# A change to a kernel

A Trainium2 kernel in Tile for eight cores. Each change is traced through the code before it is run; then its result is given, and at the end why.

## The inputs

From the reference program:

~~~python
kernel_name = 'mk_decoder_preln_d1_seqx_r8_06e241'
~~~

The reference program's inputs, by name, type and shape, before any split over the cores:

~~~text
x: bfloat16 [32, 64, 256]
ctx_1024: bfloat16 [32, 64, 128]
L0_attn_Wq: bfloat16 [256, 2048]
L0_attn_Wk: bfloat16 [256, 2048]
L0_attn_Wv: bfloat16 [256, 2048]
L0_attn_Ww: bfloat16 [256, 2048]
L0_attn_cq: bfloat16 [2048, 4]
L0_attn_ck: bfloat16 [2048, 4]
L0_attn_cv: bfloat16 [2048, 4]
L0_attn_Wf1: bfloat16 [256, 128]
L0_attn_Wf2: bfloat16 [128, 2048]
L0_attn_Wb: bfloat16 [256, 16]
L0_attn_Wg1: bfloat16 [256, 128]
L0_attn_Wg2: bfloat16 [128, 2048]
L0_attn_bg2: bfloat16 [2048]
L0_attn_norm_w: bfloat16 [128]
L0_attn_Wo: bfloat16 [2048, 256]
L0_xattn_Wq: bfloat16 [256, 2048]
L0_xattn_Wk: bfloat16 [128, 2048]
L0_xattn_Wv: bfloat16 [128, 2048]
L0_xattn_Wo: bfloat16 [2048, 256]
L0_xattn_gq: bfloat16 [128]
L0_xattn_gk: bfloat16 [128]
L0_ffn_gate_w: bfloat16 [8, 256]
L0_ffn_expert_w: bfloat16 [8, 256, 256]
L0_ffn_expert_b: bfloat16 [8, 256]
~~~

## The kernel

This version passes the check below. Lines that stand in the diff are not repeated here, as marked.

~~~python
from contextlib import ExitStack
import ml_dtypes
import numpy as np
from concourse import mybir
import concourse.bass as bass
from concourse.kernels.custom_comms.mesh import tile_mesh_allgather_device
BF = mybir.dt.bfloat16
F16 = mybir.dt.float16
F32 = mybir.dt.float32
F32R = mybir.dt.float32r
U16 = mybir.dt.uint16
ACT = mybir.ActivationFunctionType
ALU = mybir.AluOpType
AX = mybir.AxisListType
CAP = 1.0e30
SCALE = 128 ** -0.5
def input_shard_spec():
    c = ("core_a", "core_b", "hbm")
    return {"x": (c, None, None), "ctx_1024": (c, None, None)}
def _consts():
    idx = np.arange(128)
    b, s = idx // 64, idx % 64
    ch = s // 32
    same = (b[:, None] == b[None, :]) & (ch[:, None] == ch[None, :])
    ident = np.eye(128)
    m1 = np.where(same, np.where(idx[:, None] <= idx[None, :], 0.5, -0.5), 0.0)
    rb, rh, rs = idx // 64, (idx % 64) // 32, idx % 32
    base = np.where(
        b[:, None] == rb[None, :],
        np.where(s[:, None] >= 32, -0.5, np.where(s[:, None] > rs[None, :], -1.0, 0.0)),
        0.0,
    )
    sel = (b[:, None] == rb[None, :]) & (s[:, None] == rs[None, :])
    mask1 = (same & (idx[:, None] <= idx[None, :])) * 1.0
    ch_, cb_ = idx // 64, (idx % 64) // 32
    mask2 = ((rh[:, None] == ch_[None, :]) & (rb[:, None] == cb_[None, :])) * 1.0
    a = (rh[None, :] == 0) * 1.0
    cat = np.concatenate(
        [ident, m1, base * a, base * (1 - a), sel * a, sel * (1 - a), np.ones((128, 128))], axis=1
    ).astype(ml_dtypes.bfloat16)
    f = np.concatenate([np.eye(128), mask1 * (SCALE / 4), mask2 * (SCALE / 4), np.full((128, 32), -0.5)], axis=1).astype(np.float32)
    pm = np.concatenate([np.tile(mask1, (1, 4)), np.tile(mask2, (1, 2))], axis=1).astype(np.uint16)
    return cat, pm, f
def kernel(tc, ins, outs):
    nc = tc.nc
    V, S, G, T = nc.vector, nc.scalar, nc.gpsimd, nc.tensor
    out = outs[0]
    cat, pm, fc = _consts()
    cat_d = nc.inline_tensor(cat, name="kc_cat")
    pm_d = nc.inline_tensor(pm, name="kc_pm")
    fc_d = nc.inline_tensor(fc, name="kc_f")
# ... lines 52 to 62 stand in the diff
            return wp.tile(shape, dt, name=name, tag=tag or name)
        last_ln = [None]
        def act(o, i, f, **kw):
            ins_ = S.activation(o, i, f, **kw)
            if f in (ACT.Exp, ACT.Tanh):
                tc.add_manual_dep(ins_.ins, last_ln[0].ins.name,
                                  mybir.DependencyInfo(mybir.DependencyClass.NoSync, mybir.DependencyReason.DATA), reason="table order")
            return ins_
        S.preload_act_table_set("natural_log_exp_and_others")
        xs = P([128, 2, 256], BF, "xs")
        nc.sync.dma_start(out=xs[:], in_=ins["x"][:, :, :].rearrange("b s d -> (b s) d").rearrange("(a p) d -> p a d", p=128))
        cst = P([128, 896], BF, "cst")
        nc.scalar.dma_start(out=cst[:], in_=cat_d[:, :])
        ident, m1, m2a, m2b, sela, selb, ones = [cst[:, i * 128:(i + 1) * 128] for i in range(7)]
        def ld2(key, n, name):
            t = P([128, 2, n], BF, name)
            nc.sync.dma_start(out=t[:], in_=ins[key][:, :].rearrange("(a p) n -> p a n", p=128))
            return t
        wf1 = ld2("L0_attn_Wf1", 128, "wf1")
        wf2 = [W([128, 512], BF, "wf2") for _ in range(4)]
        for c in range(2):
            nc.sync.dma_start(out=wf2[c][:], in_=ins["L0_attn_Wf2"][:, c * 512:(c + 1) * 512])
        cr = P([16, 3, 512], BF, "cr")
        for i, k in enumerate(("cv", "ck", "cq")):
            nc.scalar.dma_start(out=cr[:, i, :], in_=ins["L0_attn_" + k][:, :].rearrange("(h p) i -> h (p i)", p=128))
        br = P([16, 128], BF, "br")
        nc.scalar.dma_start(out=br[:], in_=ins["L0_attn_bg2"][:].rearrange("(h p) -> h p", p=128))
        wq = [{k: W([128, 2, 512], BF, "W" + k) for k in "wkqv"} for _ in range(4)]
        def loadW(r):
            for k in "wkqv":
                nc.sync.dma_start(out=wq[r][k][:], in_=ins["L0_attn_W" + k][:, r * 512:(r + 1) * 512].rearrange("(a p) n -> p a n", p=128))
        loadW(0)
        for c in range(2, 4):
            nc.sync.dma_start(out=wf2[c][:], in_=ins["L0_attn_Wf2"][:, c * 512:(c + 1) * 512])
        wg1 = ld2("L0_attn_Wg1", 128, "wg1")
        wb = ld2("L0_attn_Wb", 16, "wb")
        wg2 = [W([128, 512], BF, "wg2") for _ in range(4)]
        nc.sync.dma_start(out=wg2[0][:], in_=ins["L0_attn_Wg2"][:, 0:512])
        fcs = P([128, 416], F32, "fcs")
        nc.sync.dma_start(out=fcs[:], in_=fc_d[:, :])
        eyef, mk1, mk2, mhalf = fcs[:, 0:128], fcs[:, 128:256], fcs[:, 256:384], fcs[:, 384:416]
        pmk = P([128, 768], U16, "pmk")
        nc.sync.dma_start(out=pmk[:], in_=pm_d[:, :])
        vr = P([3, 128], BF, "vr")
        for i, k in enumerate(("L0_attn_norm_w", "L0_xattn_gq", "L0_xattn_gk")):
            nc.sync.dma_start(out=vr[i:i + 1, :], in_=ins[k][:].rearrange("(a p) -> a p", a=1))
        for r in range(1, 4):
            loadW(r)
            nc.sync.dma_start(out=wg2[r][:], in_=ins["L0_attn_Wg2"][:, r * 512:(r + 1) * 512])
        wo = P([128, 16, 256], BF, "wo")
        nc.sync.dma_start(out=wo[:], in_=ins["L0_attn_Wo"][:, :].rearrange("(h p) n -> p h n", p=128))
        cx = P([128, 2, 128], BF, "cx")
        nc.sync.dma_start(out=cx[:], in_=ins["ctx_1024"][:, :, :].rearrange("b s d -> (b s) d").rearrange("(a p) d -> p a d", p=128))
        xwkv = P([128, 2, 2048], BF, "xwkv")
        nc.sync.dma_start(out=xwkv[:, 0], in_=ins["L0_xattn_Wk"][:, :])
        nc.sync.dma_start(out=xwkv[:, 1], in_=ins["L0_xattn_Wv"][:, :])
        xwk, xwv = xwkv[:, 0], xwkv[:, 1]
        xwq = []
        for c, k in enumerate("wkqv"):
            t = W([128, 2, 512], BF, "xwq", "W" + k)
            nc.sync.dma_start(out=t[:], in_=ins["L0_xattn_Wq"][:, c * 512:(c + 1) * 512].rearrange("(a p) n -> p a n", p=128))
            xwq.append(t)
        xwo = P([128, 16, 256], BF, "xwo")
        nc.sync.dma_start(out=xwo[:], in_=ins["L0_xattn_Wo"][:, :].rearrange("(h p) n -> p h n", p=128))
        eb = P([8, 256], BF, "eb")
        nc.sync.dma_start(out=eb[:], in_=ins["L0_ffn_expert_b"][:, :])
        gw8 = P([8, 256], BF, "gw8")
        nc.sync.dma_start(out=gw8[:], in_=ins["L0_ffn_gate_w"][:, :])
        one = P([128, 1], F32, "one")
        V.memset(one[:], 1.0)
        def layernorm(src, dst, a, tag):
            s6 = W([128, 6], F32, "s6" + tag)
            mv = W([128, 2], F32, "mv" + tag)
            V.bn_stats(s6[:], src)
            V.bn_aggr(mv[:], s6[:])
            V.tensor_scalar(mv[:, 1:2], mv[:, 1:2], 1e-5, None, op0=ALU.add)
# ... lines 139 to 145 stand in the diff
        id16 = P([128, 128], F16, "id16")
        V.tensor_copy(id16[:], ident)
        hT = P([128, 2, 256], F16, "hT")
        for a in range(2):
            hn = W([128, 256], F16, "hn")
# ... lines 151 to 157 stand in the diff
            V.tensor_copy(d[:], p[:, 0:256])
            return d
        f1T = rank1(wf1, "f1T")
        l = P([128, 2, 2048], F16, "l")
# ... lines 162 to 168 stand in the diff
                V.tensor_scalar(u[:], u[:], 1.0e19, None, op0=ALU.min)
# ... lines 170 to 182 stand in the diff
        V.tensor_scalar(bgh[:], pv_[:, 0:16], 0.5, None, op0=ALU.mult)
        nrm = P([128, 4], F32, "nrm")
        V.tensor_copy(nrm[:, 0:3], pv_[:, 16:19])
# ... lines 186 to 192 stand in the diff
        beta = P([128, 2, 16], F32, "beta")
        bv = beta[:].rearrange("p a h -> p (a h)")
        act(bv, pb[:, 0:32], ACT.Tanh, scale=0.5)
        V.tensor_scalar(bv, bv, 0.5, 0.5, op0=ALU.mult, op1=ALU.add)
        pads = []
        for i in range(4):
            t = P([128, 2, 4, 68], F16, f"pad{i}")
            V.memset(t[:], 0.0)
            pads.append(t)
        npad = [0]
        c1 = P([128, 2, 16], F32, "c1")
        c1b = P([128, 2, 16], F16, "c1b")
        c2 = P([128, 2, 8], F32, "c2")
        rd = {}
        CW = {"w": "cv", "v": "cv", "q": "cq", "k": "ck"}
        def conv_round(r):
            qk = {k: W([128, 4, 256], F16, "c" + k) for k in "wkqv"}
# ... lines 210 to 274 stand in the diff
            r2 = P([128, 4, 128], F16, f"r2m{i}")
            r1 = P([128, 4, 128], F16, f"r1m{i}")
            V.memset(a2[:].bitcast(F32), 0.0)
            V.memset(r2[:], 0.0)
            V.memset(r1[:], 0.0)
            zp.append((a2, r2, r1))
        acc1 = ps2.tile([128, 2, 256], F32, name="acc1", tag="acc")
        nz = [0]
        def half2(ap):
# ... lines 284 to 295 stand in the diff
            G.tensor_tensor(mc1[:], mk1.unsqueeze(1).to_broadcast([128, 4, 128]), c1[:, a, hs].unsqueeze(2).to_broadcast([128, 4, 128]), op=ALU.mult)
            mc2 = W([128, 2, 128], F32, "mc2")
            c2b = c2[:, a, r * 2:r * 2 + 2].unsqueeze(2).to_broadcast([128, 2, 128])
            G.tensor_tensor(mc2[:], mk2.unsqueeze(1).to_broadcast([128, 2, 128]), c2b, op=ALU.mult)
            lh = l[:, a, sl].rearrange("p (g j m) -> p g j m", g=2, j=2)
            px = pt("px")
            T.matmul(px[:], m1, l[:, a, sl], start=True, stop=True)
# ... lines 303 to 308 stand in the diff
            pA = pt("pA")
            for h in range(4):
                T.matmul(pA[:, h * 128:(h + 1) * 128], qk["k"][:, h, tok], qk["q"][:, h, tok], start=True, stop=True)
            ex = W([128, 2, 512], F32, "ex")
            act(ex[:, 0, :], px[:], ACT.Exp)
# ... lines 314 to 319 stand in the diff
            for g in range(2):
                T.transpose(pw[:, 512 + g * 128:640 + g * 128], pair0("w", g), id16[:])
# ... lines 322 to 331 stand in the diff
                T.matmul(o, A1[:, h * 128:(h + 1) * 128], E[:, h * 128:(h + 1) * 128], start=True, stop=False)
# ... lines 333 to 350 stand in the diff
            for g in range(2):
                T.transpose(pv[:, 512 + g * 128:640 + g * 128], pair0("v", g), id16[:])
            v1 = W([128, 4, 128], F16, "v1")
# ... lines 354 to 359 stand in the diff
            for h in range(4):
# ... lines 361 to 366 stand in the diff
            pR2 = pt("pR2")
            for g in range(2):
                T.matmul(pR2[:, g * 128:(g + 1) * 128], ET[:, 512 + g * 128:640 + g * 128], half2(PT[:, 2 * g:2 * g + 2, :]), start=True, stop=True)
# ... lines 370 to 375 stand in the diff
                T.matmul(o, r1m[:, h, :], v1[:, h, :], start=True, stop=False)
# ... lines 377 to 382 stand in the diff
            G.tensor_scalar(ss[:, 4:8], ss[:, 4:8], 4e-5, None, op0=ALU.mult)
            V.scalar_tensor_tensor(ss[:, 0:4], ss[:, 0:4], 1.0 / 128, ss[:, 4:8], op0=ALU.mult, op1=ALU.add)
# ... lines 385 to 390 stand in the diff
            oT = W([128, 4, 128], F16, "oT")
            V.scalar_tensor_tensor(oT[:], pOT[:, 0:512].rearrange("p (h t) -> p h t", h=4), nw, gT[:, :, tok], op0=ALU.mult, op1=ALU.mult)
# ... lines 393 to 435 stand in the diff
        V.tensor_copy(gwT[:].rearrange("p k e -> p (k e)"), pgw[:, 0:16])
        x1 = P([128, 2, 256], F32, "x1")
        h2T = P([128, 2, 256], F16, "h2T", "hT")
        for a in range(2):
            V.tensor_tensor(x1[:, a, :], acc1[:, a, :], xs[:, a, :], op=ALU.add)
            hn2 = W([128, 256], F16, "hn2", "hn")
            layernorm(x1[:, a, :], hn2[:], a, "2")
            transpose_tok(hn2, h2T, a)
# ... lines 444 to 454 stand in the diff
                        T.matmul(p[:, j * 256:(j + 1) * 256], xwq[h // 4][:, k, (h % 4) * 128:(h % 4) * 128 + 128], h2T[:, k, :], start=(k == 0), stop=(k == 1))
# ... lines 456 to 511 stand in the diff
            V.tensor_copy(h3f[:, a].rearrange("p k t -> p (k t)"), p[:, 0:256])
            S.activation(h3T[:, a].rearrange("p k t -> p (k t)"), p[:, 0:256], ACT.Copy)
            pl = pt("pl")
            for k in range(2):
# ... lines 516 to 521 stand in the diff
            V.tensor_tensor(d2[:, 0:1], m8[:, 1:2], m8[:, 0:1], op=ALU.subtract)
            act(d2[:, 0:1], d2[:, 0:1], ACT.Exp)
            V.tensor_scalar(d2[:, 1:2], d2[:, 0:1], 1.0, None, op0=ALU.add)
            V.reciprocal(d2[:, 1:2], d2[:, 1:2])
# ... lines 526 to 531 stand in the diff
            pgt = pt("pgt")
# ... lines 533 to 552 stand in the diff
        ev = every[:].rearrange("p r (a d) -> p (r a) d", a=2)
        for i in range(2):
            nc.sync.dma_start(out=of[:, i * 8:(i + 1) * 8, :], in_=ev[:, i * 8:(i + 1) * 8, :])
~~~

## The check

Each version is built for the chip and then run in the instruction-level simulator with its race detector on. The run must end, and the outputs must be finite and agree with the reference within bounds. A version can fail by a data race, a semaphore race, a deadlock, NaN or inf, wrong values, a read of memory that it has not written, or a refusal by the build. The simulator fills memory that was never written with NaN and refuses most reads of bytes that still belong to an earlier tile. Tile gives a tile its slot at its first write; tiles of one tag take their slots in the order in which the code first writes them, while other ready work may be reordered; a deadlock over slots is found when the kernel is built.

## Change 1, to the kernel above

~~~diff
--- before.py
+++ after.py
@@ -52,11 +52,27 @@
     with ExitStack() as st:
         cp = st.enter_context(tc.tile_pool(name="const", bufs=1))
         wp = st.enter_context(tc.tile_pool(name="work", bufs=2))
-        ps = st.enter_context(tc.tile_pool(name="ps", bufs=7, space=bass.MemoryType.PSUM))
+        psA = st.enter_context(tc.tile_pool(name="psA", bufs=2, space=bass.MemoryType.PSUM))
+        psB = st.enter_context(tc.tile_pool(name="psB", bufs=2, space=bass.MemoryType.PSUM))
+        psC = st.enter_context(tc.tile_pool(name="psC", bufs=3, space=bass.MemoryType.PSUM))
         ps2 = st.enter_context(tc.tile_pool(name="ps2", bufs=1, space=bass.MemoryType.PSUM))
-        def pt(name, dt=F32):
-            n = 512 if dt in (F32, F32R) else 1024
-            return ps.tile([128, n], dt, tag="ps", name=name)
+        def mkpt(pool, tag):
+            def f(name, dt=F32):
+                n = 512 if dt in (F32, F32R) else 1024
+                return pool.tile([128, n], dt, tag=tag, name=name + tag)
+            return f
+        ptA, ptB, ptC = mkpt(psA, "A"), mkpt(psB, "B"), mkpt(psC, "C")
+        pts = (ptA, ptB)
+        def run(*gens):
+            gens = [list(g) if isinstance(g, tuple) else [g, 1] for g in gens]
+            while gens:
+                for g in list(gens):
+                    for _ in range(g[1]):
+                        try:
+                            next(g[0])
+                        except StopIteration:
+                            gens.remove(g)
+                            break
         def P(shape, dt, name, tag=None):
             return cp.tile(shape, dt, name=name, tag=tag or name)
         def W(shape, dt, name, tag=None):
@@ -139,7 +155,7 @@
             G.tensor_tensor(mv[:, 1:2], mv[:, 1:2], mhalf[:, 0:1], op=ALU.pow)
             V.tensor_scalar(dst, src, mv[:, 0:1], mv[:, 1:2], op0=ALU.subtract, op1=ALU.mult)
         def transpose_tok(hn, d, a):
-            p = pt("ptr", F16)
+            p = pts[a]("ptr", F16)
             for k in range(2):
                 T.transpose(p[:, k * 128:(k + 1) * 128], hn[:, k * 128:(k + 1) * 128], id16[:])
             V.tensor_copy(d[:, :, a * 128:(a + 1) * 128], p[:, 0:256].rearrange("p (k t) -> p k t", k=2))
@@ -151,7 +167,7 @@
             layernorm(xs[:, a, :], hn[:], a, "1")
             transpose_tok(hn, hT, a)
         def rank1(w, name):
-            p = pt("pr" + name)
+            p = ptC("pr" + name)
             for k in range(2):
                 T.matmul(p[:, 0:256], w[:, k, :], hT[:, k, :], start=(k == 0), stop=(k == 1))
             d = P([128, 256], F16, name)
@@ -162,7 +178,7 @@
         for c in range(4):
             for a in range(2):
                 sl = slice(c * 512, (c + 1) * 512)
-                p = pt("pz")
+                p = pts[a]("pz")
                 T.matmul(p[:], f1T[:, a * 128:(a + 1) * 128], wf2[c][:], start=True, stop=True)
                 u = W([128, 512], F32, "u", "sc")
                 S.activation(u[:], p[:], ACT.Exp, scale=-1.0)
@@ -170,13 +186,13 @@
                 last_ln[0] = S.activation(l[:, a, sl], u[:], ACT.Ln, bias=one[:])
         cw = {}
         for i, k in enumerate(("cv", "ck", "cq")):
-            p = pt("pcw", BF)
+            p = ptC("pcw", BF)
             v = cr[:, i, :].rearrange("h (p i) -> h i p", i=4)
             for j in range(4):
                 T.transpose(p[:, j * 16:(j + 1) * 16], v[:, j, :], ident[0:16, 0:16])
             cw[k] = P([128, 16, 4], BF, "cw" + k)
             V.tensor_copy(cw[k][:], p[:, 0:64].rearrange("p (i h) -> p h i", i=4))
-        pv_ = pt("pvec", BF)
+        pv_ = ptC("pvec", BF)
         T.transpose(pv_[:, 0:16], br[:], ident[0:16, 0:16])
         T.transpose(pv_[:, 16:19], vr[:], ident[0:3, 0:3])
         bgh = P([128, 16], F32, "bgh")
@@ -186,7 +202,7 @@
         V.tensor_scalar(nrm[:, 3:4], nrm[:, 1:2], nrm[:, 2:3], SCALE, op0=ALU.mult, op1=ALU.mult)
         nw, gqk = nrm[:, 0:1], nrm[:, 3:4]
         g1T = rank1(wg1, "g1T")
-        pb = pt("pb")
+        pb = ptC("pb")
         for a in range(2):
             for k in range(2):
                 T.matmul(pb[:, a * 16:(a + 1) * 16], hT[:, k, a * 128:(a + 1) * 128], wb[:, k, :], start=(k == 0), stop=(k == 1))
@@ -210,65 +226,87 @@
             gT = W([128, 4, 256], F16, "gT")
             sub = {k: W([128, 2, 4, 2, 32], F16, "sub" + k) for k in "wkv"}
             rd[r] = (qk, gT, sub)
-            pss = pt("pss")
-            for hp in range(2):
+            hs = slice(r * 4, r * 4 + 4)
+            rn = W([128, 2, 4], F32, "rn")
+            diags = {}
+            def mkdiag(hp, k):
                 h0 = r * 4 + hp * 2
-                diag = {}
-                for k in ("cv", "ck", "cq"):
-                    diag[k] = W([128, 8, 128], BF, "dg" + k)
-                    G.affine_select(
-                        diag[k][:], cw[k][:, h0:h0 + 2, :].rearrange("p h i -> p (h i)").unsqueeze(2).to_broadcast([128, 8, 128]),
-                        pattern=[[0, 8], [-1, 128]], compare_op=ALU.is_equal, fill=0.0, base=0, channel_multiplier=1)
-                for k in "wkqv":
-                    p = pt("pp")
+                d = diags[hp, k] = W([128, 8, 128], BF, "dg" + k)
+                G.affine_select(
+                    d[:], cw[k][:, h0:h0 + 2, :].rearrange("p h i -> p (h i)").unsqueeze(2).to_broadcast([128, 8, 128]),
+                    pattern=[[0, 8], [-1, 128]], compare_op=ALU.is_equal, fill=0.0, base=0, channel_multiplier=1)
+            def proj(hp, k):
+                p = ptC("pp")
+                for j in range(2):
+                    for kk in range(2):
+                        T.matmul(p[:, j * 256:(j + 1) * 256], wq[r][k][:, kk, (hp * 2 + j) * 128:(hp * 2 + j + 1) * 128], hT[:, kk, :],
+                                 start=(kk == 0), stop=(kk == 1))
+                pad = pads[npad[0] % 4]
+                npad[0] += 1
+                src = p[:].rearrange("p (j b t) -> p j b t", j=2, b=4)
+                if r == 0 or k == "q":
+                    V.tensor_copy(pad[:, :, :, 4:68], src)
+                else:
+                    S.activation(pad[:, :, :, 4:68], src, ACT.Copy)
+                return pad
+            def taps(hp, k, pad):
+                pc = ptC("pc")
+                for j in range(2):
+                    for i in range(4):
+                        T.matmul(pc[:, j * 256:(j + 1) * 256], diags[hp, CW[k]][:, j * 4 + i, :], pad[:, j, :, 1 + i:65 + i],
+                                 start=(i == 0), stop=(i == 3))
+                th = W([128, 512], F32, "th")
+                act(th[:], pc[:], ACT.Tanh, scale=0.5)
+                V.scalar_tensor_tensor(qk[k][:, hp * 2:hp * 2 + 2, :].rearrange("p h t -> p (h t)"), th[:], 1.0, pc[:],
+                                       op0=ALU.add, op1=ALU.mult)
+                if k in sub:
+                    G.tensor_copy(sub[k][:, hp], qk[k][:, hp * 2:hp * 2 + 2, :].rearrange("p j (b t) -> p b j t", b=4)[:, :, :, 0:32])
+            def ssq(hp):
+                w2 = W([128, 2, 256], BF, "w2")
+                V.tensor_tensor(w2[:], qk["w"][:, hp * 2:hp * 2 + 2, :], qk["w"][:, hp * 2:hp * 2 + 2, :], op=ALU.mult)
+                pss = ptC("pss")
+                for a in range(2):
                     for j in range(2):
-                        for kk in range(2):
-                            T.matmul(p[:, j * 256:(j + 1) * 256], wq[r][k][:, kk, (hp * 2 + j) * 128:(hp * 2 + j + 1) * 128], hT[:, kk, :],
-                                     start=(kk == 0), stop=(kk == 1))
-                    pad = pads[npad[0] % 4]
-                    npad[0] += 1
-                    src = p[:].rearrange("p (j b t) -> p j b t", j=2, b=4)
-                    if k in "wq":
-                        V.tensor_copy(pad[:, :, :, 4:68], src)
-                    else:
-                        S.activation(pad[:, :, :, 4:68], src, ACT.Copy)
-                    pc = pt("pc")
-                    for j in range(2):
-                        for i in range(4):
-                            T.matmul(pc[:, j * 256:(j + 1) * 256], diag[CW[k]][:, j * 4 + i, :], pad[:, j, :, 1 + i:65 + i],
-                                     start=(i == 0), stop=(i == 3))
-                    th = W([128, 512], F32, "th")
-                    act(th[:], pc[:], ACT.Tanh, scale=0.5)
-                    V.scalar_tensor_tensor(qk[k][:, hp * 2:hp * 2 + 2, :].rearrange("p h t -> p (h t)"), th[:], 1.0, pc[:],
-                                           op0=ALU.add, op1=ALU.mult)
-                    if k in sub:
-                        G.tensor_copy(sub[k][:, hp], qk[k][:, hp * 2:hp * 2 + 2, :].rearrange("p j (b t) -> p b j t", b=4)[:, :, :, 0:32])
-                    if k == "w":
-                        w2 = W([128, 2, 256], BF, "w2")
-                        G.tensor_tensor(w2[:], qk["w"][:, hp * 2:hp * 2 + 2, :], qk["w"][:, hp * 2:hp * 2 + 2, :], op=ALU.mult)
-                        for a in range(2):
-                            for j in range(2):
-                                c = a * 4 + hp * 2 + j
-                                T.matmul(pss[:, c:c + 1], w2[:, j, a * 128:(a + 1) * 128], ones[:, 0:1], start=True, stop=True)
-                p = pt("pg")
+                        c = a * 2 + j
+                        T.matmul(pss[:, c:c + 1], w2[:, j, a * 128:(a + 1) * 128], ones[:, 0:1], start=True, stop=True)
+                V.tensor_scalar(rn[:, :, hp * 2:hp * 2 + 2], pss[:, 0:4].rearrange("p (a j) -> p a j", a=2), 4e-6, None, op0=ALU.add)
+            def gate(hp):
+                p = ptC("pg")
                 for j in range(2):
                     T.matmul(p[:, j * 256:(j + 1) * 256], wg2[r][:, (hp * 2 + j) * 128:(hp * 2 + j + 1) * 128], g1T[:], start=True, stop=True)
                 for j in range(2):
-                    act(gT[:, hp * 2 + j, :], p[:, j * 256:(j + 1) * 256], ACT.Tanh, scale=0.5, bias=bgh[:, h0 + j:h0 + j + 1])
+                    h = r * 4 + hp * 2 + j
+                    act(gT[:, hp * 2 + j, :], p[:, j * 256:(j + 1) * 256], ACT.Tanh, scale=0.5, bias=bgh[:, h:h + 1])
                 gv = gT[:, hp * 2:hp * 2 + 2, :].rearrange("p h t -> p (h t)")
                 G.tensor_scalar(gv, gv, 0.5, 0.5, op0=ALU.mult, op1=ALU.add)
-            hs = slice(r * 4, r * 4 + 4)
-            rn = W([128, 2, 4], F32, "rn")
+            units = [(hp, k) for hp in range(2) for k in "wkqv"]
+            prev = None
+            for n, (hp, k) in enumerate(units):
+                if k == "w":
+                    for kk in ("cv", "ck", "cq"):
+                        mkdiag(hp, kk)
+                pad = proj(hp, k)
+                if prev is not None:
+                    taps(*prev)
+                    if prev[1] == "k":
+                        ssq(prev[0])
+                prev = (hp, k, pad)
+                yield
+            taps(*prev)
+            yield
             rv = rn[:].rearrange("p a h -> p (a h)")
-            V.tensor_scalar(rv, pss[:, 0:8], 4e-6, None, op0=ALU.add)
             G.tensor_tensor(rv, rv, mhalf[:, 0:8], op=ALU.pow)
             G.tensor_tensor(c1[:, :, hs], rn[:], beta[:, :, hs], op=ALU.mult)
             G.tensor_copy(c1b[:, :, hs], c1[:, :, hs])
-            pc2 = pt("pc2")
+            gate(0)
+            yield
+            pc2 = ptC("pc2")
             cpair = c1b[:, :, hs].rearrange("p a (g j) -> p a g j", j=2)
             T.matmul(pc2[:, 0:4], sela, cpair[:, :, :, 0], start=True, stop=False)
             T.matmul(pc2[:, 0:4], selb, cpair[:, :, :, 1], start=False, stop=True)
             V.tensor_copy(c2[:, :, r * 2:r * 2 + 2], pc2[:, 0:4].rearrange("p (a g) -> p a g", a=2))
+            gate(1)
+            yield
         zp = []
         for i in range(2):
             a2 = P([128, 4, 128], F32R, f"a2m{i}")
@@ -284,12 +322,12 @@
             return ap.rearrange("p g (b t) -> p g b t", b=2)[:, :, :, 32:64]
         def attn_group(r, a):
             qk, gT, sub = rd[r]
+            pt = pts[a]
             h0 = r * 4
             hs = slice(h0, h0 + 4)
             sl = slice(h0 * 128, (h0 + 4) * 128)
             tok = slice(a * 128, (a + 1) * 128)
-            a2m, r2m, r1m = zp[nz[0] % 2]
-            nz[0] += 1
+            a2m, r2m, r1m = zp[a]
             def pair0(k, g):
                 return sub[k][:, g, 2 * a:2 * a + 2].rearrange("p b j t -> p (b j t)")
             mc1 = W([128, 4, 128], F32, "mc1")
@@ -303,6 +341,7 @@
             px2 = pt("px2")
             T.matmul(px2[:, 0:256], m2a, lh[:, :, 0, :], start=True, stop=False)
             T.matmul(px2[:, 0:256], m2b, lh[:, :, 1, :], start=False, stop=True)
+            yield
             for g in range(2):
                 T.matmul(px2[:, 256 + g * 128:384 + g * 128], pair0("k", g), half2(qk["q"][:, 2 * g:2 * g + 2, tok]), start=True, stop=True,
                          skip_group_check=True)
@@ -314,6 +353,7 @@
             act(ex[:, 1, :], px[:], ACT.Exp, scale=-1.0)
             ex2 = W([128, 256], F32, "ex2")
             act(ex2[:], px2[:, 0:256], ACT.Exp)
+            yield
             pw = pt("pw", F16)
             for h in range(4):
                 T.transpose(pw[:, h * 128:(h + 1) * 128], qk["w"][:, h, tok], id16[:])
@@ -322,10 +362,12 @@
             E = W([128, 768], F32R, "E")
             V.scalar_tensor_tensor(E[:, 0:512], ex[:, 0, :], CAP, pw[:, 0:512], op0=ALU.min, op1=ALU.mult)
             V.tensor_tensor(E[:, 512:768], ex2[:], pw[:, 512:768], op=ALU.mult)
+            yield
             A1 = W([128, 512], F32R, "A1")
             V.tensor_tensor(A1[:], pA[:], mc1[:].rearrange("p h t -> p (h t)"), op=ALU.mult)
             V.tensor_tensor(half2(a2m[:]), px2[:, 256:512].rearrange("p (g b t) -> p g b t", g=4, b=2),
                             mc2[:].rearrange("p g (j b t) -> p (g j) b t", j=2, b=2), op=ALU.mult)
+            yield
             pS = pt("pS")
             for h in range(4):
                 o = pS[:, h * 128:(h + 1) * 128]
@@ -333,18 +375,21 @@
                 T.matmul(o, a2m[:, h, :], E[:, 512 + (h // 2) * 128:640 + (h // 2) * 128], start=False, stop=True)
             sc = W([128, 4, 128], F32, "sc")
             V.scalar_tensor_tensor(sc[:].rearrange("p h t -> p (h t)"), ex[:, 1, :], CAP, pS[:], op0=ALU.min, op1=ALU.mult)
+            yield
             mx = W([128, 4], F32, "mx")
             V.tensor_reduce(mx[:], sc[:], axis=AX.X, op=ALU.max, negate=True)
             sm = W([128, 4], F32, "sm")
             aw = W([128, 4, 128], F16, "aw")
             for h in range(4):
                 act(aw[:, h, :], sc[:, h, :], ACT.Exp, bias=mx[:, h:h + 1], accum_out=sm[:, h:h + 1])
+            yield
             ET = W([128, 768], F32R, "ET")
             for lo, hi in ((0, 512), (512, 768)):
                 pET = pt("pET")
                 for c in range(lo, hi, 128):
                     T.transpose(pET[:, c - lo:c - lo + 128], E[:, c:c + 128].bitcast(F32), eyef)
                 S.activation(ET[:, lo:hi], pET[:, 0:hi - lo], ACT.Copy)
+            yield
             pv = pt("pv", F16)
             for h in range(4):
                 T.transpose(pv[:, h * 128:(h + 1) * 128], qk["v"][:, h, tok], id16[:])
@@ -354,6 +399,7 @@
             v2 = W([128, 2, 128], F16, "v2")
             V.tensor_tensor(v1[:], pv[:, 0:512].rearrange("p (h d) -> p h d", h=4), c1[:, a, hs].unsqueeze(2).to_broadcast([128, 4, 128]), op=ALU.mult)
             V.tensor_tensor(v2[:], pv[:, 512:768].rearrange("p (h d) -> p h d", h=2), c2b, op=ALU.mult)
+            yield
             Pt = W([128, 512], F32R, "Pt")
             V.scalar_tensor_tensor(Pt[:], ex[:, 1, :], CAP, aw[:].rearrange("p h t -> p (h t)"), op0=ALU.min, op1=ALU.mult)
             pPT = pt("pPT")
@@ -361,6 +407,7 @@
                 T.transpose(pPT[:, h * 128:(h + 1) * 128], Pt[:, h * 128:(h + 1) * 128].bitcast(F32), eyef)
             PT = W([128, 4, 128], F32R, "PT")
             V.tensor_copy(PT[:].rearrange("p h t -> p (h t)"), pPT[:])
+            yield
             pR = pt("pR")
             for h in range(4):
                 T.matmul(pR[:, h * 128:(h + 1) * 128], ET[:, h * 128:(h + 1) * 128], PT[:, h, :], start=True, stop=True)
@@ -370,6 +417,7 @@
             V.copy_predicated(r1m[:].rearrange("p h t -> p (h t)"), pmk[:, 0:512], pR[:])
             V.tensor_tensor(half2(r2m[:]), pR2[:, 0:256].rearrange("p (g b t) -> p g b t", g=4, b=2),
                             pmk[:, 512:768].rearrange("p (g b t) -> p g b t", g=4, b=2), op=ALU.mult)
+            yield
             pO = pt("pO")
             for h in range(4):
                 o = pO[:, h * 128:(h + 1) * 128]
@@ -377,6 +425,7 @@
                 T.matmul(o, r2m[:, h, :], v2[:, h // 2, :], start=False, stop=True)
             sq = W([128, 4, 128], BF, "sq")
             S.activation(sq[:].rearrange("p h t -> p (h t)"), pO[:], ACT.Square)
+            yield
             ss = W([128, 8], F32, "ss")
             V.tensor_reduce(ss[:, 0:4], sq[:], axis=AX.X, op=ALU.add)
             G.tensor_tensor(ss[:, 4:8], sm[:], sm[:], op=ALU.mult)
@@ -385,6 +434,7 @@
             G.tensor_tensor(ss[:, 0:4], ss[:, 0:4], mhalf[:, 0:4], op=ALU.pow)
             og = W([128, 4, 128], F16, "og")
             V.tensor_tensor(og[:], pO[:].rearrange("p (h d) -> p h d", h=4), ss[:, 0:4].unsqueeze(2).to_broadcast([128, 4, 128]), op=ALU.mult)
+            yield
             pOT = pt("pOT", F16)
             for h in range(4):
                 T.transpose(pOT[:, h * 128:(h + 1) * 128], og[:, h, :], id16[:])
@@ -393,43 +443,50 @@
             for h in range(4):
                 T.matmul(acc1[:, a, :], oT[:, h, :], wo[:, h0 + h, :], start=(r == 0 and h == 0 and a == 0), stop=(r == 3 and h == 3 and a == 1),
                          skip_group_check=True)
+        kx = P([128, 16, 256], F16, "kx")
+        vx = P([128, 4, 8, 128], F16, "vx")
+        def kv_x():
+            pcx = ptC("pcx", BF)
+            for a in range(2):
+                T.transpose(pcx[:, a * 128:(a + 1) * 128], cx[:, a, :], ident)
+            cT = P([128, 256], BF, "cT")
+            V.tensor_copy(cT[:], pcx[:, 0:256])
+            for c in range(4):
+                for a in range(2):
+                    p = ptC("pkx")
+                    T.matmul(p[:], cT[:, a * 128:(a + 1) * 128], xwk[:, c * 512:(c + 1) * 512], start=True, stop=True)
+                    k2 = W([128, 4, 128], BF, "k2", "sq")
+                    S.activation(k2[:].rearrange("p h d -> p (h d)"), p[:], ACT.Square)
+                    kr = W([128, 4], F32, "kr")
+                    V.tensor_reduce(kr[:], k2[:], axis=AX.X, op=ALU.add)
+                    V.tensor_scalar(kr[:], kr[:], 1.0 / 128, 1e-5, op0=ALU.mult, op1=ALU.add)
+                    G.tensor_tensor(kr[:], kr[:], mhalf[:, 0:4], op=ALU.pow)
+                    kn = W([128, 4, 128], F16, "kn", "og")
+                    V.tensor_tensor(kn[:], p[:].rearrange("p (h d) -> p h d", h=4), kr[:].unsqueeze(2).to_broadcast([128, 4, 128]), op=ALU.mult)
+                    pk = ptC("pkT", F16)
+                    for h in range(4):
+                        T.transpose(pk[:, h * 128:(h + 1) * 128], kn[:, h, :], id16[:])
+                    S.activation(kx[:, c * 4:c * 4 + 4, a * 128:(a + 1) * 128], pk[:, 0:512].rearrange("p (h t) -> p h t", h=4), ACT.Copy)
+                    yield
+            xwv_v = xwv.rearrange("p (g j d) -> p g j d", j=2, d=128)
+            for b in range(4):
+                for half in range(2):
+                    p = ptC("pvx")
+                    for j in range(2):
+                        T.matmul(p[64 * j:64 * j + 64, :], cT[:, b * 64:(b + 1) * 64], xwv_v[:, half * 4:half * 4 + 4, j, :], start=True, stop=True)
+                    S.activation(vx[:, b, half * 4:half * 4 + 4, :].rearrange("p g d -> p (g d)"), p[:], ACT.Copy)
+                    yield
+        run(conv_round(0))
         for r in range(4):
-            conv_round(r)
-            for a in range(2):
-                attn_group(r, a)
-        pcx = pt("pcx", BF)
-        for a in range(2):
-            T.transpose(pcx[:, a * 128:(a + 1) * 128], cx[:, a, :], ident)
-        cT = P([128, 256], BF, "cT")
-        V.tensor_copy(cT[:], pcx[:, 0:256])
-        kx = P([128, 16, 256], F16, "kx")
-        for c in range(4):
-            for a in range(2):
-                p = pt("pkx")
-                T.matmul(p[:], cT[:, a * 128:(a + 1) * 128], xwk[:, c * 512:(c + 1) * 512], start=True, stop=True)
-                k2 = W([128, 4, 128], BF, "k2", "sq")
-                S.activation(k2[:].rearrange("p h d -> p (h d)"), p[:], ACT.Square)
-                kr = W([128, 4], F32, "kr")
-                V.tensor_reduce(kr[:], k2[:], axis=AX.X, op=ALU.add)
-                V.tensor_scalar(kr[:], kr[:], 1.0 / 128, 1e-5, op0=ALU.mult, op1=ALU.add)
-                G.tensor_tensor(kr[:], kr[:], mhalf[:, 0:4], op=ALU.pow)
-                kn = W([128, 4, 128], F16, "kn", "og")
-                V.tensor_tensor(kn[:], p[:].rearrange("p (h d) -> p h d", h=4), kr[:].unsqueeze(2).to_broadcast([128, 4, 128]), op=ALU.mult)
-                pk = pt("pkT", F16)
-                for h in range(4):
-                    T.transpose(pk[:, h * 128:(h + 1) * 128], kn[:, h, :], id16[:])
-                S.activation(kx[:, c * 4:c * 4 + 4, a * 128:(a + 1) * 128], pk[:, 0:512].rearrange("p (h t) -> p h t", h=4), ACT.Copy)
-        vx = P([128, 4, 8, 128], F16, "vx")
-        xwv_v = xwv.rearrange("p (g j d) -> p g j d", j=2, d=128)
-        for b in range(4):
-            for half in range(2):
-                p = pt("pvx")
-                for j in range(2):
-                    T.matmul(p[64 * j:64 * j + 64, :], cT[:, b * 64:(b + 1) * 64], xwv_v[:, half * 4:half * 4 + 4, j, :], start=True, stop=True)
-                S.activation(vx[:, b, half * 4:half * 4 + 4, :].rearrange("p g d -> p (g d)"), p[:], ACT.Copy)
+            g = [attn_group(r, 0), attn_group(r, 1)]
+            if r < 3:
+                g.append(conv_round(r + 1))
+            else:
+                g.append(kv_x())
+            run(*g)
         ew = P([128, 8, 2, 256], BF, "ew", "xwkv")
         nc.sync.dma_start(out=ew[:], in_=ins["L0_ffn_expert_w"][:, :, :].rearrange("e (a p) n -> p e a n", p=128))
-        pgw = pt("pgw", BF)
+        pgw = ptC("pgw", BF)
         for k in range(2):
             T.transpose(pgw[:, k * 8:(k + 1) * 8], gw8[:, k * 128:(k + 1) * 128], ident[0:8, 0:8])
         gwT = P([128, 2, 8], F32, "gwT")
@@ -444,11 +501,11 @@
         qx = P([128, 16, 256], F16, "qx", "l")
         rq = P([128, 2, 16], F32, "rq")
         acc2 = ps2.tile([128, 2, 256], F32, name="acc2", tag="acc")
-        for hh in range(2):
+        def qx_half(hh):
             h0 = hh * 8
-            pq1 = pt("pq1")
+            pq1 = None
             for hp in range(hh * 4, hh * 4 + 4):
-                p = pt("pqx")
+                p = ptC("pqx")
                 for j in range(2):
                     h = hp * 2 + j
                     for k in range(2):
@@ -456,56 +513,71 @@
                 V.tensor_scalar(qx[:, hp * 2:hp * 2 + 2, :].rearrange("p h t -> p (h t)"), p[:], gqk, None, op0=ALU.mult)
                 q2 = W([128, 2, 256], BF, "q2", "sq")
                 S.activation(q2[:].rearrange("p h t -> p (h t)"), p[:], ACT.Square)
+                if pq1 is None:
+                    pq1 = ptC("pq1")
                 for j in range(2):
                     for a in range(2):
                         c = a * 8 + (hp - hh * 4) * 2 + j
                         T.matmul(pq1[:, c:c + 1], q2[:, j, a * 128:(a + 1) * 128], ones[:, 0:1], start=True, stop=True)
+                yield
             rqs = rq[:, :, h0:h0 + 8]
             V.tensor_scalar(rqs, pq1[:, 0:16].rearrange("p (a h) -> p a h", a=2), 1.0 / 128, 1e-5, op0=ALU.mult, op1=ALU.add)
             for a in range(2):
                 G.tensor_tensor(rq[:, a, h0:h0 + 8], rq[:, a, h0:h0 + 8], mhalf[:, 0:8], op=ALU.pow)
-            for a in range(2):
-                p = pt("psx")
-                for b in range(2):
-                    for h in range(8):
-                        T.matmul(p[64 * b:64 * b + 64, h * 64:(h + 1) * 64], qx[:, h0 + h, a * 128 + b * 64:a * 128 + b * 64 + 64],
-                                 kx[:, h0 + h, (2 * a + b) * 64:(2 * a + b) * 64 + 64], start=True, stop=True)
-                s3 = W([128, 8, 64], F32, "s3", "sc")
-                V.tensor_tensor(s3[:], p[:].rearrange("p (h s) -> p h s", h=8), rq[:, a, h0:h0 + 8].unsqueeze(2).to_broadcast([128, 8, 64]), op=ALU.mult)
-                mx = W([128, 8], F32, "mxx")
-                V.tensor_reduce(mx[:], s3[:], axis=AX.X, op=ALU.max)
-                V.tensor_tensor(s3[:], s3[:], mx[:].unsqueeze(2).to_broadcast([128, 8, 64]), op=ALU.subtract)
-                ax = W([128, 8, 64], F16, "ax", "aw")
-                act(ax[:], s3[:], ACT.Exp)
-                sm = W([128, 8], F32, "smx")
-                V.tensor_reduce(sm[:], ax[:], axis=AX.X, op=ALU.add)
-                V.reciprocal(sm[:], sm[:])
-                V.tensor_tensor(ax[:], ax[:], sm[:].unsqueeze(2).to_broadcast([128, 8, 64]), op=ALU.mult)
-                pT = pt("pxT", F16)
+            yield
+        def xunit(hh, a):
+            h0 = hh * 8
+            pt = pts[a]
+            p = pt("psx")
+            for b in range(2):
+                for h in range(8):
+                    T.matmul(p[64 * b:64 * b + 64, h * 64:(h + 1) * 64], qx[:, h0 + h, a * 128 + b * 64:a * 128 + b * 64 + 64],
+                             kx[:, h0 + h, (2 * a + b) * 64:(2 * a + b) * 64 + 64], start=True, stop=True)
+            s3 = W([128, 8, 64], F32, "s3", "sc")
+            V.tensor_tensor(s3[:], p[:].rearrange("p (h s) -> p h s", h=8), rq[:, a, h0:h0 + 8].unsqueeze(2).to_broadcast([128, 8, 64]), op=ALU.mult)
+            yield
+            mx = W([128, 8], F32, "mxx")
+            V.tensor_reduce(mx[:], s3[:], axis=AX.X, op=ALU.max)
+            V.tensor_tensor(s3[:], s3[:], mx[:].unsqueeze(2).to_broadcast([128, 8, 64]), op=ALU.subtract)
+            ax = W([128, 8, 64], F16, "ax", "aw")
+            act(ax[:], s3[:], ACT.Exp)
+            yield
+            sm = W([128, 8], F32, "smx")
+            V.tensor_reduce(sm[:], ax[:], axis=AX.X, op=ALU.add)
+            V.reciprocal(sm[:], sm[:])
+            V.tensor_tensor(ax[:], ax[:], sm[:].unsqueeze(2).to_broadcast([128, 8, 64]), op=ALU.mult)
+            yield
+            pT = pt("pxT", F16)
+            for g in range(4):
+                T.transpose(pT[:, g * 128:(g + 1) * 128], ax[:, 2 * g:2 * g + 2, :].rearrange("p h s -> p (h s)"), id16[:])
+            aT = W([128, 4, 128], F16, "aT", "og")
+            V.tensor_copy(aT[:].rearrange("p g t -> p (g t)"), pT[:, 0:512])
+            for j in range(2):
+                yield
+                po = pt("pxo")
                 for g in range(4):
-                    T.transpose(pT[:, g * 128:(g + 1) * 128], ax[:, 2 * g:2 * g + 2, :].rearrange("p h s -> p (h s)"), id16[:])
-                aT = W([128, 4, 128], F16, "aT", "og")
-                V.tensor_copy(aT[:].rearrange("p g t -> p (g t)"), pT[:, 0:512])
-                for j in range(2):
-                    po = pt("pxo")
-                    for g in range(4):
-                        for b in range(2):
-                            T.matmul(po[:, g * 128 + b * 64:g * 128 + b * 64 + 64],
-                                     vx[64 * j:64 * j + 64, 2 * a + b, hh * 4 + g, :], aT[64 * j:64 * j + 64, g, b * 64:(b + 1) * 64],
-                                     start=True, stop=True)
-                    xoT = W([128, 4, 128], F16, "xoT", "oT")
-                    S.activation(xoT[:].rearrange("p h t -> p (h t)"), po[:], ACT.Copy)
-                    for g in range(4):
-                        T.matmul(acc2[:, a, :], xoT[:, g, :], xwo[:, h0 + 2 * g + j, :], start=(a == 0 and hh == 0 and j == 0 and g == 0),
-                                 stop=(a == 1 and hh == 1 and j == 1 and g == 3), skip_group_check=True)
+                    for b in range(2):
+                        T.matmul(po[:, g * 128 + b * 64:g * 128 + b * 64 + 64],
+                                 vx[64 * j:64 * j + 64, 2 * a + b, hh * 4 + g, :], aT[64 * j:64 * j + 64, g, b * 64:(b + 1) * 64],
+                                 start=True, stop=True)
+                xoT = W([128, 4, 128], F16, "xoT", "oT")
+                S.activation(xoT[:].rearrange("p h t -> p (h t)"), po[:], ACT.Copy)
+                for g in range(4):
+                    T.matmul(acc2[:, a, :], xoT[:, g, :], xwo[:, h0 + 2 * g + j, :], start=(a == 0 and hh == 0 and j == 0 and g == 0),
+                             stop=(a == 1 and hh == 1 and j == 1 and g == 3), skip_group_check=True)
+        run(qx_half(0))
+        run(xunit(0, 0), xunit(0, 1), qx_half(1))
+        run(xunit(1, 0), xunit(1, 1))
         x2 = P([128, 2, 256], F32, "x2")
         h3f = P([128, 2, 2, 128], F32, "h3f")
         h3T = P([128, 2, 2, 128], F16, "h3T")
         fin = P([128, 2, 256], BF, "fin")
-        for a in range(2):
+        def ffn(a):
+            pt = pts[a]
             V.tensor_tensor(x2[:, a, :], acc2[:, a, :], x1[:, a, :], op=ALU.add)
             h3 = W([128, 256], F32, "h3", "A1")
             layernorm(x2[:, a, :], h3[:], a, "3")
+            yield
             p = pt("p3")
             for k in range(2):
                 T.transpose(p[:, k * 128:(k + 1) * 128], h3[:, k * 128:(k + 1) * 128], eyef)
@@ -516,6 +588,7 @@
                 T.matmul(pl[:, 0:8], h3f[:, a, k, :], gwT[:, k, :], start=(k == 0), stop=(k == 1))
             lg = W([128, 8], F32, "lg")
             V.tensor_copy(lg[:], pl[:, 0:8])
+            yield
             m8 = W([128, 8], F32, "m8")
             V.max(m8[:], lg[:])
             d2 = W([128, 2], F32, "d2")
@@ -526,6 +599,7 @@
             eg = W([128, 8], F32, "eg")
             V.tensor_scalar(eg[:], lg[:], m8[:, 0:1], None, op0=ALU.subtract)
             act(eg[:], eg[:], ACT.Exp)
+            yield
             gt = W([128, 8], F32, "gt")
             V.tensor_scalar(gt[:], lg[:], m8[:, 1:2], d2[:, 1:2], op0=ALU.is_ge, op1=ALU.mult)
             V.tensor_tensor(gt[:], gt[:], eg[:], op=ALU.mult)
@@ -533,20 +607,23 @@
             T.transpose(pgt[0:8, 0:128], gt[:], eyef)
             gtT = W([8, 128], F16, "gtT")
             V.tensor_copy(gtT[:], pgt[0:8, 0:128])
+            yield
             pbi = pt("pbi")
             T.matmul(pbi[:, 0:256], gtT[:], eb[:], start=True, stop=True)
-            acc = W([128, 256], F32, "acc", "Pt")
+            acc = W([128, 256], F32, "acc", ("Pt", "sc")[a])
             V.tensor_tensor(acc[:], pbi[:, 0:256], x2[:, a, :], op=ALU.add)
             acc = acc[:]
             for e2 in range(4):
+                yield
                 py = pt("py")
                 for k in range(2):
                     T.matmul(py[:], h3T[:, a, k, :], ew[:, 2 * e2:2 * e2 + 2, k, :], start=(k == 0), stop=(k == 1))
                 for j in range(2):
                     e = e2 * 2 + j
-                    nxt = fin[:, a, :] if e == 7 else W([128, 256], F32, "acc", "Pt")[:]
+                    nxt = fin[:, a, :] if e == 7 else W([128, 256], F32, "acc", ("Pt", "sc")[a])[:]
                     V.scalar_tensor_tensor(nxt, py[:, j * 256:(j + 1) * 256], gt[:, e:e + 1], acc, op0=ALU.mult, op1=ALU.add)
                     acc = nxt
+        run(ffn(0), ffn(1))
         every = P([128, 8, 512], BF, "every", "kx")
         tile_mesh_allgather_device(tc, every[:], fin[:].rearrange("p a n -> p (a n)"), "R p f -> S p R f", replica_groups=[list(range(8))])
         of = out[:, :, :].rearrange("b s d -> (b s) d").rearrange("(r a p) d -> p (r a) d", a=2, p=128)
~~~

### Trace

1. Hunks in order.
   - Pools: PSUM pool `ps` (7 slots) becomes `psA` 2, `psB` 2, `psC` 3, with `ps2` 1 kept. `run` steps generators in turn.
   - `transpose_tok` and `pz` use `pts[a]`. `rank1`, `pcw`, `pvec` and `pb` use `ptC`.
   - `conv_round` becomes a generator with `mkdiag`, `proj`, `taps`, `ssq`, `gate`. `w2` moves from G to V, `pss` becomes one tile per `hp`, and the pad copy changes engine.
   - `attn_group` becomes a generator on `pts[a]`, with masks `zp[a]`.
   - `kv_x` holds the context projections. `kx` and `vx` are declared earlier.
   - The main loop runs two attention groups beside the next conv round, or beside `kv_x`.
   - `qx_half`, `xunit` and `ffn` are generators. The `acc` tag is `("Pt", "sc")[a]`.

2. PSUM space. Each slot is 512 fp32 or 1024 two-byte elements, which is 2048 bytes, one bank. 2+2+3+1 = 8 banks, and the Trainium skill's PSUM page gives 8 per partition. It fits exactly, as 7+1 did.

3. `run`. Each entry is `[gen, 1]`. One `next` is called, and on `StopIteration` the entry is removed and the inner loop breaks. Iteration is over `list(gens)`, so removal skips nobody. All generators finish before `run` returns.

4. Conv bookkeeping. Units are (0,w),(0,k),(0,q),(0,v),(1,w)...(1,v).
   - n=0: diags for hp 0, `proj(0,w)`, no taps.
   - n=1: `proj(0,k)`, `taps(0,w)`.
   - n=2: `taps(0,k)`, then `ssq(0)`, whose `qk["w"][:, 0:2]` was written at n=1.
   - n=4: diags for hp 1, then `taps(0,v)` with `diags[0,"cv"]`. Tag `dgcv` has two slots, so both diags live together.
   - n=6: `ssq(1)`. After the loop: `taps(1,v)`.
   Pads rotate over four; at most two are in use, and reuse waits on taps three units back.

5. Is `rn` fully written before `G.tensor_tensor(rv, rv, ...)`? `ssq(0)` writes `rn[:, :, 0:2]` and `ssq(1)` writes `rn[:, :, 2:4]`, with `c = a * 2 + j` matching `"p (a j) -> p a j"`. All 8 values are covered. The four column matmuls each have `start=True`; by the PSUM page this clears bits, not data, so earlier columns remain. `V.tensor_scalar` has one PSUM input, and `w2` on V has SBUF inputs at partition 0. Legal.

6. `ptC` slots in conv. Code order is pp, pc, sometimes pss, pp, pc. pp is released by the pad copy and pc by the `scalar_tensor_tensor`, both printed before the next tile. Three slots suffice. In `qx_half`, `pq1` lives across four `pqx`; it is first written after the first `pqx`, leaving two slots.

7. Attention with only two slots per tag: can it deadlock? First writes run px, px2, pA, pw, pS.
   - px takes slot 0, px2 slot 1. pA needs px or px2 released. px's readers are the two `act(ex...)` calls, printed after pA's matmuls, but they need px, an `ex` slot and, by the table order, the last `Ln` issued before them. They do not depend on pA, so ScalarE can run them first.
   - pw needs px2 or pA released. pA's reader is `A1`, printed after `E`, which reads pw. If VectorE were held to code order, `E` would wait for pw, pw for `A1`, and `A1` for `E`.
   - The rule fixes first-write order only within one tag, and `A1` and `E` have different tags. `A1` needs pA, mc1 and an A1 slot from the previous round; none needs pw. The a2m product likewise needs px2, mc2 and the earlier pS read of `zp[a]`. Both are ready work and may go ahead of `E`. There is no real cycle.
   - pS comes after pw's reader `E` and the two releases above.

8. Rest of attention: the two pET tiles are copied out each time; pv is read by v1 and v2; pPT by PT; pR and pR2 by the mask writes before pO; pO by sq and og, with pOT in the other slot. Then px of the next round. At most two are live. Groups a=0 and a=1 use different pools, so neither holds the other's slots.

9. SBUF work tags under interleaving. Each tag has two slots, and each attention run writes one tile for a=0 and one for a=1. Round r+1's tiles wait for round r's, whose readers are earlier in code. For `cw`, `gT` and `subk`, conv r+1 takes the slot of round r-1, whose attention is already complete in code while round r's is in use. `sq` and `og` shared with `k2` and `kn` at r=3: the eight `kn` steps come before `og` of the same run, and each `kn` ends at its `pkT` transposes. No circular wait forms.

10. Weights: `wq` has two slots for four rounds, then `xwq`. The load of round 2 waits on `proj` of round 0, round 3 on round 1, and `xwq` on rounds 2 and 3. None of those projections depends on a load that waits for it; `wo`, printed later, has its own space.

11. `acc1`: both halves share one bank, and only r=0, h=0, a=0 has `start`. If a=1 wrote first, its bits would be cleared by a=0's start. Both generators have equal yields and a=0 is stepped first, so code puts a=0's four matmuls first. Tile keeps TensorE writes to one bank in queue order within a tensor. `acc2` has the same arrangement, and its stop at a=1, hh=1, j=1, g=3 is last. Order is preserved.

12. `zp[a]`: previously `nz[0] % 2` with a=0,1 alternating gave the same index. The masked zeros persist.

13. `xunit`: psx, pxT and pxo use two slots in turn. s3, ax, aT and xoT each have one tile per a at a time. `qx_half(1)` writes other heads of `qx` and `rq`. po of j=0 and j=1 are separate tiles, so row tiles do not share a live bank.

14. `ffn`: each acc chain needs two live tiles. With a single tag, two chains would need four. `("Pt", "sc")[a]` gives each chain its own two: initial, e=0, then e=1 reuses the initial one after e=0 read it. Both tags hold 2048 bytes, acc 1024.

15. Names: every printed `pt(` lies inside `attn_group`, `xunit` or `ffn`, which bind `pt = pts[a]`. `cT` and `xwv_v` are local to `kv_x`; `kx` and `vx` are filled before `run(qx_half(0))`. `ew` takes `xwkv` after `kv_x` finished reading. No SBUF tag is added.

16. Weighing. The riskiest new access is pw's first write in a two-slot tag while px2 and pA have readers printed later. It closes because `A1` and the a2m product depend on nothing from pw and may be issued earlier. No other fault was found, so a pass is forecast, with the residual risk in a slot deadlock at build.

Verdict before the run: it passes the check (chance of passing: 80 in 100).

### Result

The version passed the check.

## Why change 1 passed

A near version deadlocked:

~~~text
concourse.bass_interp.DeadlockException: Deadlock detected!
Tile pyA_2852 (needed by I-2853, InstMatmult from kernel.py::620) is waiting for a slot of tag 'A' of pool 'psA' (bufs=2); all of that tag's slots are held by pyA_2824, pyA_2838.
Tile acc_2827 (needed by I-2828, InstTensorScalarPtr from kernel.py::624) is waiting for a slot of tag 'Pt' of pool 'work' (bufs=2); all of that tag's slots are held by acc_2818, acc_2822.
Tile pyB_2859 (needed by I-2860, InstMatmult from kernel.py::620) is waiting for a slot of tag 'B' of pool 'psB' (bufs=2); all of that tag's slots are held by pyB_2831, pyB_2845.
[cut]
~~~

From that version to this one:

~~~diff
--- before.py
+++ after.py
@@ -611,5 +611,5 @@
             pbi = pt("pbi")
             T.matmul(pbi[:, 0:256], gtT[:], eb[:], start=True, stop=True)
-            acc = W([128, 256], F32, "acc", "Pt")
+            acc = W([128, 256], F32, "acc", ("Pt", "sc")[a])
             V.tensor_tensor(acc[:], pbi[:, 0:256], x2[:, a, :], op=ALU.add)
             acc = acc[:]
@@ -621,5 +621,5 @@
                 for j in range(2):
                     e = e2 * 2 + j
-                    nxt = fin[:, a, :] if e == 7 else W([128, 256], F32, "acc", "Pt")[:]
+                    nxt = fin[:, a, :] if e == 7 else W([128, 256], F32, "acc", ("Pt", "sc")[a])[:]
                     V.scalar_tensor_tensor(nxt, py[:, j * 256:(j + 1) * 256], gt[:, e:e + 1], acc, op0=ALU.mult, op1=ALU.add)
                     acc = nxt
~~~

It passes because each FFN chain owns a tag. `run(ffn(0), ffn(1))` interleaves two accumulator chains, and the change printed `("Pt", "sc")[a]`, so a=0 cycles through the two `Pt` slots and a=1 through the two `sc` slots. Each step writes `nxt` while reading `acc`, so a chain needs two live tiles. Its third tile takes the initial tile's slot once e=0 has read it.

The near version put both chains on `Pt`. By the printed order, `acc_2818` is likely the initial tile of a=0 and `acc_2822` that of a=1. Together they fill both slots. `acc_2827` is needed by I-2828, the first `V.scalar_tensor_tensor`, which is also the reader that must finish before `acc_2818` is free. The instruction therefore waits on itself, and a=1 is no better off.

The `py` lines are consequences: `pyA_2824` and `pyA_2838` are read by those stalled chains, so `pyA_2852` gets no slot. Likewise on `B`.

The rule is that a tile takes a slot at its first write and holds it until all its accessors, here last its readers, are done. It comes from the stated Tile behaviour and the message's "held by". In the kernel before change 1, the `a` loop ran one chain at a time, so two `Pt` slots sufficed. The build found this deadlock, so no program reached a chip.

The trace in hindsight. Step 14 decided it: it gave each chain its own two tiles, the exact point of the near version's failure.

Step 14, "two chains would need four", is false: in code order three would do, since a=0's e=0 takes the third slot and frees its initial tile for e=1 (three slots: not run).

Step 10, "`xwq` on rounds 2 and 3", is false: the loop writes one `xwq` tile per tag, so each needs one slot, round 2's.

Step 16 called pw in step 7 the riskiest access. The result settles that build doubt: the two-slot `A` and `B` tags do not deadlock in attention. No step rested on left-out lines.

To carry over. When loop iterations become interleaved generators sharing a Tile tag, count the tiles live across all generators. Where an instruction writes a new tile while reading the old one, check that a slot is free before that instruction.
